# A change to a kernel

A Trainium2 kernel in Tile. Each change is traced through the code before it is run; then its result is given, and at the end why.

## The inputs

The reference program's inputs, by name, type and shape:

~~~text
x: float32 [64, 64, 256]
ctx_1024: float32 [64, 256, 256]
mask_BxS2_bf0: bool [64, 256]
L0_xattn_Wq: float32 [256, 256]
L0_xattn_bq: float32 [256]
L0_xattn_Wk: float32 [256, 256]
L0_xattn_bk: float32 [256]
L0_xattn_Wv: float32 [256, 256]
L0_xattn_bv: float32 [256]
L0_xattn_Wo: float32 [256, 256]
L0_xattn_bo: float32 [256]
L0_attn_Wq: float32 [256, 128]
L0_attn_Wk: float32 [256, 128]
L0_attn_Wg1: float32 [256, 16]
L0_attn_Wg2: float32 [16, 128]
L0_attn_Wv: float32 [256, 256]
L0_attn_Wg: float32 [256, 256]
L0_attn_bg: float32 [256]
L0_attn_Wo: float32 [256, 256]
L0_ffn_shared_gate: float32 [256, 704]
L0_ffn_shared_up: float32 [256, 704]
L0_ffn_shared_down: float32 [704, 256]
L0_ffn_routed_gate: float32 [7, 256, 704]
L0_ffn_routed_up: float32 [7, 256, 704]
L0_ffn_routed_down: float32 [7, 704, 256]
L0_ffn_Wr: float32 [256, 7]
L0_ffn_routing_bias: float32 [7]
~~~

## The kernel

This version passes the check below. Parts that the changes do not touch are left out, as marked.

~~~python
from contextlib import ExitStack
import numpy as np
import concourse.bass as bass
import concourse.tile as tile
from concourse import mybir
from concourse._compat import with_exitstack
F32 = mybir.dt.float32
U8 = mybir.dt.uint8
U32 = mybir.dt.uint32
I32 = mybir.dt.int32
F32R = mybir.dt.float32r
BF16 = mybir.dt.bfloat16
AF = mybir.ActivationFunctionType
ALU = mybir.AluOpType
PSUM = bass.MemoryType.PSUM
DRAM = bass.MemoryType.DRAM
P = 128
D = 256
NB = 64
SQ = 64
SK = 256
H = 16
TB = 512
NBLK = NB * SQ // TB
NT = TB // P
BPB = TB // SQ
HID = 704
TT = 384
NTT = TT // P
NTILE = (2 * NB * SQ + 7 * (TT - 1)) // TT
SHARED_FIRST = 4
WK = 2 * HID
WCOLS = 2 * WK + 6 * D
WCUT = (0, WK, 2 * WK, WCOLS)
EPS = 1e-5
NEG = -float(np.finfo(np.float32).max)
_CONST = [
    ("ident", P), ("rope", 3 * SK), ("causal", SK), ("iota", 8), ("mean", P), ("head", H),
    ("red", P + 8), ("ltri", P), ("tile_no", 64), ("slot_no", P + 1),
]
_AT, _W = {}, 0
# ... lines 42 to 44 left out
def _constants():
    p = np.arange(P)
    c = {}
    c["ident"] = np.eye(P)
    inv = (np.float32(1.0) / np.float32(10000.0) ** (np.arange(0, 16, 2, dtype=np.float32) / np.float32(16))).astype(np.float32)
    t = (np.arange(SK, dtype=np.float32)[None, :] * inv[:, None]).astype(np.float32)
    cos, sin = np.cos(t)[(p // 8) % 8], np.sin(t)[(p // 8) % 8]
    c["rope"] = np.concatenate([-sin, cos, sin], 1)
    i = (p % SQ)[:, None]
    j = np.arange(SK)[None, :]
    c["causal"] = np.where(j - i >= SK - SQ + 1, NEG, 0.0)
    c["iota"] = np.broadcast_to(np.arange(8)[None, :], (P, 8))
    c["mean"] = ((p // 8)[:, None] == (p // 8)[None, :]) / 16.0
    c["head"] = ((p // 8)[:, None] == np.arange(H)[None, :]) / 16.0
    c["red"] = np.arange(P + 8)[None, :] == (p // 8 * 8 + 7)[:, None]
    c["ltri"] = p[:, None] < p[None, :]
    c["tile_no"] = np.broadcast_to(TT * np.arange(64)[None, :], (P, 64))
    c["slot_no"] = np.concatenate([np.broadcast_to(p[None, :], (P, P)), p[:, None]], 1)
    main = np.concatenate([np.asarray(c[n], np.float32).reshape(P, w) for n, w in _CONST], 1)
    return np.ascontiguousarray(main)
@with_exitstack
def perceiver_layer(ctx: ExitStack, tc: tile.TileContext, a: dict, out: bass.AP):
    nc = tc.nc
    x = a["x"]
    keep = ctx.enter_context(tc.tile_pool(name="keep", bufs=1))
    def const(pool, name):
        lo, hi = _AT[name]
        t = pool.tile([P, hi - lo], F32, tag=f"c_{name}", name=f"c_{name}")
        nc.sync.dma_start(t, a["const"][:, lo:hi])
        return t
    def rows(pool, name, k=2):
        src = a[name]
        t = pool.tile([P, k, src.shape[1]], F32, tag=f"w_{name}", name=f"w_{name}")
        nc.sync.dma_start(t, src.rearrange("(k p) n -> p k n", p=P))
        return t
    def column(pool, name):
        t = pool.tile([P, 2], F32, tag=f"v_{name}", name=f"v_{name}")
        nc.sync.dma_start(t, a[name])
        return t
    def spread(pool, name):
        n = a[name].shape[0]
        t = pool.tile([P, n], F32, tag=f"s_{name}", name=f"s_{name}")
        nc.sync.dma_start(t, a[name].unsqueeze(0).to_broadcast([P, n]))
        return t
    ident = const(keep, "ident")
    eps = keep.tile([P, 1], F32, tag="eps", name="eps")
    nc.vector.memset(eps, EPS)
    dr = ctx.enter_context(tc.tile_pool(name="dram", bufs=1, space=DRAM))
    xn_d = dr.tile([NB * SQ, D], F32, tag="xn_d", name="xn_d")
    xs_d = dr.tile([NB * SQ, D], F32, tag="xs_d", name="xs_d")
    tiles = lambda t, lo, n: t[lo * P : (lo + n) * P, :].rearrange("(t p) d -> p t d", p=P)
    NG = NB * SQ // P
    logit = keep.tile([P, NG, 8], F32, tag="logit", name="logit")
    def split(hi, lo, src, eng):
        nc.scalar.copy(hi, src)
        eng.tensor_sub(lo, src, hi.bitcast(F32))
    half = keep.tile([P, NT], F32, tag="half", name="half")
    nc.vector.memset(half, -0.5)
    def layernorm(xb, xn, sb):
        st = sb.tile([P, NT, 6], F32, tag="ln_st", name="ln_st", bufs=2)
        mv = sb.tile([P, NT, 2], F32, tag="ln_mv", name="ln_mv", bufs=2)
        rs = sb.tile([P, NT], F32, tag="ln_rs", name="ln_rs", bufs=2)
        for t in range(NT):
            nc.vector.bn_stats(st[:, t, :], xb[:, t, :])
            nc.vector.bn_aggr(mv[:, t, :], st[:, t, :])
        nc.vector.tensor_scalar_add(rs, mv[:, :, 1], EPS)
        nc.gpsimd.tensor_tensor(rs, rs, half, ALU.pow)
        for t in range(NT):
            nc.vector.tensor_scalar(
                xn[:, t, :], xb[:, t, :], mv[:, t, 0:1], rs[:, t : t + 1], ALU.subtract, ALU.mult
            )
    with ExitStack() as mix:
        cw = mix.enter_context(tc.tile_pool(name="mixw", bufs=1))
        sb = mix.enter_context(tc.tile_pool(name="mix", bufs=1))
        ps = mix.enter_context(tc.tile_pool(name="mixps", bufs=2, space=PSUM))
        dm = mix.enter_context(tc.tile_pool(name="mixdram", bufs=2, space=DRAM))
        def parts(shape, tag, pool=sb, bufs=None):
            kw = {} if bufs is None else {"bufs": bufs}
            return tuple(
                pool.tile(shape, F32R, tag=f"{tag}_{s}", name=f"{tag}_{s}", **kw) for s in "hl"
            )
        def weight(name, k=2):
            n = a[name].shape[1]
            w = parts([P, k, n], f"w_{name}", cw)
            src = a[name].rearrange("(k p) n -> p k n", p=P)
            for i in range(0, k, 2):
                t = sb.tile([P, 2, D], F32, tag="oU", name="w_st", bufs=3)
                s = t[:, :, 0:n]
                nc.sync.dma_start(s, src[:, i : i + 2, :])
                split(w[0][:, i : i + 2, :], w[1][:, i : i + 2, :], s, nc.vector)
            return w
        def project(pt, w, cols, xT):
            i = 0
            for k in range(2):
                for u, v in ((0, 0), (1, 0), (0, 1)):
                    nc.tensor.matmul(pt, w[u][:, k, cols], xT[v][:, k, :], start=(i == 0), stop=(i == 5))
                    i += 1
        def project_rows(pt, xT, cols, w, nk=2):
            i = 0
            for k in range(nk):
                for u, v in ((0, 0), (0, 1), (1, 0)):
                    nc.tensor.matmul(
                        pt, xT[u][:, k, cols], w[v][:, k, :], start=(i == 0), stop=(i == 3 * nk - 1)
                    )
                    i += 1
        xs = {}
        def normed_T(xn, tag):
            parts_ = tag != "l_o"
            if parts_:
                xT = parts([P, 2, TB], tag)
            else:
                xT = sb.tile([P, 2, TB], F32, tag="l_o", name="xT")
            for k in range(2):
                pt = ps.tile([P, TB], F32, tag="l", name="ln_ps", bufs=LB)
                for t in range(NT):
                    nc.tensor.transpose(pt[:, t * P : (t + 1) * P], xn[:, t, k * P : (k + 1) * P], ident)
                if parts_:
                    split(xT[0][:, k, :], xT[1][:, k, :], pt, nc.vector)
                else:
                    nc.scalar.copy(xT[:, k, :], pt)
                yield 1
            return xT
        wq = weight("xa_Wq")
        bq = column(cw, "xa_bq")
        bk = column(cw, "xa_bk")
        rtab = const(cw, "rope")
        KB, LB = 1, 1
        NST = 2
        kst = [cw.tile([P, 8, SK], F32R, tag=f"kst{i}", name=f"kst{i}") for i in range(NST)]
        qst = [cw.tile([P, 8, 2, SQ], F32R, tag=f"qst{i}", name=f"qst{i}") for i in range(NST)]
        for t in kst:
            nc.gpsimd.memset(t.bitcast(F32), 0.0)
        for t in qst:
            nc.gpsimd.memset(t.bitcast(F32), 0.0)
        ctxs, cTs, vs, kds, qds = {}, {}, {}, {}, {}
        def load_ctx(bp):
            t = sb.tile([P, 2, 2 * SK], F32, tag="ctx", name="ctx")
            nc.sync.dma_start(t, a["ctxT"][bp])
            ctxs[bp] = t
        load_ctx(0)
        wk = weight("xa_Wk")
        wv = weight("xa_Wv")
        causal = const(cw, "causal")
        def rope(w, b, xT, n, scale, dst, tag):
            r = TB // n
            T = sb.tile([P, 2, TB], F32, tag="T", name="T", bufs=2)
            t2 = sb.tile([P, 2, TB], F32, tag="t2", name="t2", bufs=2)
            v3 = lambda t: t.rearrange("p (r n) -> p r n", n=n)
            for g, (o, d) in enumerate(((SK, T), (0, t2))):
                pt = ps.tile([P, TB], F32, tag=tag, name="qk_ps", bufs=KB if tag == "kv" else LB)
                project(pt, w, slice(g * P, (g + 1) * P), xT)
                for e in range(2):
                    nc.vector.scalar_tensor_tensor(
                        v3(d[:, e, :]), v3(pt), b[:, g : g + 1],
                        rtab[:, o + e * SK : o + e * SK + n].unsqueeze(1).to_broadcast([P, r, n]),
                        ALU.add, ALU.mult,
                    )
                yield 1
            nc.gpsimd.tensor_add(T, T, t2)
            hi, lo = t2.bitcast(F32R), T.bitcast(F32R)
            nc.scalar.mul(hi, T, scale)
            if scale == 1.0:
                nc.gpsimd.tensor_sub(lo, T, t2)
            else:
                nc.vector.scalar_tensor_tensor(lo, T, scale, t2, ALU.mult, ALU.subtract)
            yield 2
            for i in range(2):
                for par in range(2):
                    nc.sync.dma_start(
                        dst[i][par].rearrange("e r t -> r e t"), (t2, T)[i][par * 64 : par * 64 + 64]
                    )
        def stack(tag):
            return [dm.tile([2, 2, 64, TB], F32, tag=f"{tag}{i}", name=f"{tag}{i}") for i in range(2)]
        def queries(blk):
            xn = sb.tile([P, NT, D], F32, tag="xn", name="xn")
            nc.sync.dma_start(xn, tiles(x, blk * NT, NT))
            yield 2
            layernorm(xn, xn, sb)
            yield 2
            xT = yield from normed_T(xn, "qT")
            qds[blk] = stack("qd")
            yield from rope(wq, bq, xT, SQ, 0.25, qds[blk], "l")
        def keys(bp):
            c = ctxs.pop(bp)
            cT = parts([P, 2, 2 * SK], "ctx", bufs=2)
            cTs[bp] = cT
            for k in range(2):
                split(cT[0][:, k, :], cT[1][:, k, :], c[:, k, :], nc.gpsimd)
            if bp + 1 < NB // 2:
                load_ctx(bp + 1)
            yield 2
            kds[bp] = stack("kd")
            yield from rope(wk, bk, cT, SK, 1.0, kds[bp], "kv")
        def values(bp):
            cT = cTs.pop(bp)
            for b in range(2):
                v = sb.tile([P, 2, 2 * D], F32R, tag="v", name="v", bufs=3)
                vs[2 * bp + b] = v
                pt = ps.tile([P, 2, D], F32, tag="kv", name="v_ps", bufs=KB)
                for c2 in range(2):
                    i = 2 * b + c2
                    project_rows(pt[:, c2, :], cT, slice(i * P, (i + 1) * P), wv)
                v4 = v.rearrange("p c (h s d) -> p c h s d", s=2, d=16)
                p4 = pt.rearrange("p c (h d) -> p c h d", d=16)
                split(v4[:, :, :, 0, :], v4[:, :, :, 1, :], p4, nc.vector)
                yield 4
        sums, outs, probs = {}, {}, {}
        def scores_begin(b):
            blk, r = divmod(b, BPB)
            kd = kds[b // 2]
            ks = kst[b % NST]
            for i, part in enumerate((0, 0, 1)):
                nc.sync.dma_start(
                    ks[32 * i : 32 * i + 32].bitcast(F32),
                    kd[part].rearrange("par e (f n) t -> (par e f) n t", n=8)[
                        :, :, (b % 2) * SK : (b % 2 + 1) * SK
                    ],
                )
            qs = qst[b % NST]
            for i, part in enumerate((0, 1, 0)):
                for par in range(2):
                    nc.sync.dma_start(
                        qs[32 * i + 16 * par : 32 * i + 16 * par + 16, :, par, :].bitcast(F32),
                        qds[blk][part][par].rearrange("e (f n) t -> (e f) n t", n=8)[
                            :, :, r * SQ : (r + 1) * SQ
                        ],
                    )
            pad = sb.tile([P, SK], U8, tag="pad", name="pad", bufs=3)
            nc.sync.dma_start(pad, a["mask"][b : b + 1, :].to_broadcast([P, SK]))
            neg = sb.tile([P, SK], F32, tag="neg", name="neg", bufs=2)
            nc.vector.scalar_tensor_tensor(neg, pad, NEG, causal, ALU.mult, ALU.min)
            if b % 2 == 0:
                sums[b // 2] = sb.tile([P, 8, 2], F32, tag="sm", name="sm", bufs=3)
                outs[b // 2] = sb.tile([P, 4, 2, SQ], F32, tag="oU", name="oU", bufs=3)
            probs[b] = (neg, {})
        def scores_part(b, g):
            neg, prs = probs[b]
            sm = sums[b // 2]
            ks, qs = kst[b % NST], qst[b % NST]
            pt = ps.tile([P, 2, SK], F32, tag="sc", name="sc_ps")
            pr = sb.tile([P, 2, SK], F32, tag="pr", name="pr", bufs=4)
            mx = sb.tile([P, 2], F32, tag="mx", name="mx", bufs=4)
            for i in range(2):
                n = 2 * g + i
                nc.tensor.matmul(
                    pt[:, i, :], qs[:, n].rearrange("p h q -> p (h q)"), ks[:, n, :],
                    start=True, stop=True,
                )
            for i in range(2):
                nc.vector.tensor_tensor_reduce(
                    out=pr[:, i, :], in0=pt[:, i, :], in1=neg, scale=-1.0, scalar=-NEG,
                    op0=ALU.add, op1=ALU.min, accum_out=mx[:, i : i + 1],
                )
            for i in range(2):
                n = 2 * g + i
                nc.scalar.activation(
                    pr[:, i, :], pr[:, i, :], AF.Exp, bias=mx[:, i : i + 1], scale=-1.0,
                    accum_out=sm[:, n, b % 2 : b % 2 + 1],
                )
            prs[g] = pr
        avs, pTs = {}, {}
        def transpose_part(b, g):
            pr = probs[b][1].pop(g)
            pt = ps.tile([P, 2, SK], F32, tag="pt", name="pt_ps")
            for c2 in range(2):
                for i in range(2):
                    nc.tensor.transpose(
                        pt[:, c2, i * P : (i + 1) * P], pr[:, i, c2 * P : (c2 + 1) * P], ident
                    )
            pT = parts([P, 2, SK], "pT", bufs=2)
            split(pT[0], pT[1], pt, nc.vector)
            pTs[b, g] = pT
        def values_part(b, g):
            v, pT = vs[b], pTs.pop((b, g))
            if g % 2 == 0:
                avs[b] = ps.tile([P, 2, SK], F32, tag="av", name="av_ps", bufs=1)
            av = avs[b]
            for c2 in range(2):
                for u in range(2):
                    nc.tensor.matmul(
                        av[:, g % 2, :], v[:, c2, g * P : (g + 1) * P], pT[u][:, c2, :],
                        start=(c2 == 0 and u == 0), stop=(c2 == 1 and u == 1),
                    )
            if g % 2 == 1:
                oU = outs[b // 2]
                for j in range(4):
                    p4 = slice(32 * j, 32 * j + 32)
                    dst, src = oU[p4, g - 1 : g + 1, b % 2, :], av[p4, :, j * SQ : (j + 1) * SQ]
                    if j % 2:
                        nc.vector.tensor_copy(dst, src)
                    else:
                        nc.scalar.copy(dst, src)
        def attention_out(h):
            blk, t = divmod(h, NT)
            if t == 0:
                xs[blk] = sb.tile([P, NT, D], F32, tag="xr", name="xr")
            xb = xs[blk][:, t, :]
            nc.sync.dma_start(xb, x[h * P : (h + 1) * P, :])
            s2 = sums.pop(h).rearrange("p n b -> p (n b)")
            nc.vector.reciprocal(s2, s2)
            pt = ps.tile([P, TB], F32, tag="l", name="sm_ps", bufs=LB)
            nc.tensor.transpose(pt[0:16, 0:P], s2, ident)
            sT = sb.tile([16, P], F32, tag="sT", name="sT")
            nc.scalar.copy(sT, pt[0:16, 0:P])
            sd = dm.tile([2, 16, SQ], F32, tag="sd", name="sd")
            nc.sync.dma_start(sd.rearrange("h n q -> n h q"), sT.rearrange("n (h q) -> n h q", h=2))
            R = sb.tile([P, 4, 2 * SQ], F32, tag="R", name="R")
            for j in range(4):
                src = sd[j % 2].rearrange("(g i b) q -> g i (b q)", i=2, b=2)[:, j // 2, :]
                nc.sync.dma_start(
                    R[32 * j : 32 * j + 32], src.unsqueeze(0).to_broadcast([32, 4, 2 * SQ])
                )
            yield 3
            nc.gpsimd.tensor_add(xb, xb, bo)
            oU = outs.pop(h).rearrange("p g b q -> p g (b q)")
            nc.gpsimd.tensor_mul(oU, oU, R)
            on = parts([P, 4, P], "on")
            split(on[0], on[1], oU, nc.gpsimd)
            yield 2
            pt = ps.tile([P, D], F32, tag="l", name="o_ps", bufs=LB)
            project_rows(pt, on, slice(0, P), wo, 4)
            nc.vector.tensor_tensor(xb, xb, pt, ALU.add)
            nc.sync.dma_start(xs_d[h * P : (h + 1) * P, :], xb)
            if t == NT - 1:
                yield 1
                spawn(linear_attention(blk))
        def linear_attention(blk):
            one = lambda tag, bufs=1, shape=(P, TB): sb.tile(list(shape), F32, tag=tag, name=tag, bufs=bufs)
            psum = lambda: ps.tile([P, TB], F32, tag="l", name="l_ps", bufs=LB)
            two = lambda t: t.unsqueeze(1).to_broadcast([P, 2, TB])
            xn = one("l_gate", 1, (P, NT, D))
            layernorm(xs.pop(blk), xn, sb)
            yield 2
            xT = yield from normed_T(xn, "xT")
            v = one("l_o", 1, (P, 2, TB))
            vd = dm.tile([2, P, TB], F32, tag="vd", name="vd")
            for c in range(2):
# ... lines 382 to 391 left out
            def load_v(i):
                c, e = divmod(2 * i, 8)
                vb = one("l_vb", 2, (P, 2, TB))
                src = vd[c].rearrange("(h e) t -> h e t", e=8)[:, e : e + 2, :]
                nc.sync.dma_start(
                    vb.rearrange("p e t -> p (e t)"),
                    src.rearrange("h e t -> h (e t)").unsqueeze(1).to_broadcast([H, 8, 2 * TB]),
                )
                return vb
# ... lines 401 to 421 left out
            def reduce(i, s):
                nonlocal acc
                for j in range(2):
                    e = (2 * i + j) % 8
                    if e == 0:
                        acc = ps.tile([P, TB], F32, tag="o", name="l_acc", bufs=1)
                    nc.tensor.matmul(
                        acc, red[:, 7 - e : 7 - e + P], s[:, j, :], start=(e == 0), stop=(e == 7)
                    )
                if i % 4 == 3:
                    nc.scalar.copy(o[:, i // 4, :], acc)
# ... lines 433 to 465 left out
            vt = ps.tile([P, NT, H], F32, tag="l", name="var_ps", bufs=LB)
# ... lines 467 to 491 left out
            for h in range(2):
                pt = ps.tile([P, 2, D], F32, tag="l", name="lo_ps", bufs=LB)
# ... lines 494 to 496 left out
                yield 1
            nc.sync.dma_start(tiles(xs_d, blk * NT, NT), xb)
            xn = one("l_gate", 1, (P, NT, D))
            layernorm(xb, xn, sb)
            nc.sync.dma_start(tiles(xn_d, blk * NT, NT), xn)
            yield 1
            xT = yield from normed_T(xn, "l_o")
            pt = ps.tile([P, NT, 8], F32, tag="l", name="r_ps", bufs=LB)
            for t in range(NT):
                for k in range(2):
                    nc.tensor.matmul(
                        pt[:, t, 0:7], xT[:, k, t * P : (t + 1) * P], wr[:, k, :],
                        start=(k == 0), stop=(k == 1),
                    )
            nc.vector.tensor_tensor(
                logit[:, blk * NT : (blk + 1) * NT, 0:7], pt[:, :, 0:7],
                rb.unsqueeze(1).to_broadcast([P, NT, 7]), ALU.mult,
            )
        running, now = [], 0
        def spawn(steps):
            running.append([now, steps])
        def run_due():
            for r in list(running):
                while r[0] <= now:
                    wait = next(r[1], None)
                    if wait is None:
                        running.remove(r)
                        break
                    r[0] += wait
        def run_all(*steps):
            for f in steps:
                for _ in f:
                    pass
        run_all(queries(0), keys(0), values(0), keys(1))
        wo = weight("xa_Wo", 4)
        gwq, gwk, gwv, gwg, gwo = (weight(f"at_{n}") for n in ("Wq", "Wk", "Wv", "Wg", "Wo"))
        gbg = column(cw, "at_bg")
        mean, hmean, red = const(cw, "mean"), const(cw, "head"), const(cw, "red")
        wr = rows(cw, "ff_Wr")
        rb = spread(cw, "ff_rb")
        gw12 = parts([P, 2, P], "w_g12", cw)
        g1 = sb.tile([16, D], F32, tag="oU", name="g1", bufs=3)
        g2 = sb.tile([16, P], F32, tag="oU", name="g2", bufs=3)
        nc.sync.dma_start(g1, a["at_Wg1T"])
        nc.sync.dma_start(g2, a["at_Wg2"])
        pt = ps.tile([P, 2, P], F32, tag="l", name="g12_ps", bufs=LB)
        for k in range(2):
            nc.tensor.matmul(pt[:, k, :], g1[:, k * P : (k + 1) * P], g2, start=True, stop=True)
        split(gw12[0], gw12[1], pt, nc.vector)
        bo = spread(cw, "xa_bo")
        bv = column(cw, "xa_bv")
        wos = sb.tile([P, 2, D], F32, tag="oU", name="w_st", bufs=3)
        nc.sync.dma_start(wos, a["xa_Wo1"].rearrange("(k p) n -> p k n", p=P))
        bvb = sb.tile([P, 2, P], F32, tag="oU", name="bvb", bufs=3)
        nc.vector.tensor_copy(bvb, bv.unsqueeze(2).to_broadcast([P, 2, P]))
        pt = ps.tile([P, D], F32, tag="l", name="bo_ps", bufs=LB)
        for k in range(2):
            nc.tensor.matmul(pt, bvb[:, k, :], wos[:, k, :], start=(k == 0), stop=(k == 1))
        nc.vector.tensor_tensor(bo, bo, pt, ALU.add)
        scores_begin(0)
        for b in range(NB + 1):
            if b + 1 < NB:
                scores_begin(b + 1)
            if b % 2 == 0 and b // 2 + 2 < NB // 2:
                spawn(keys(b // 2 + 2))
            if b % BPB == 3 and b // BPB + 1 < NBLK:
                spawn(queries(b // BPB + 1))
            for g in range(4):
                now += 1
                if b > 0:
                    transpose_part(b - 1, g)
                    if g > 0:
                        values_part(b - 1, g - 1)
                if b < NB:
                    scores_part(b, g)
                if g == 0 and b > 1:
                    values_part(b - 2, 3)
                    if b % 2 == 1:
                        spawn(attention_out((b - 3) // 2))
                if g == 0 and b % 2 == 1 and b // 2 + 1 < NB // 2:
                    spawn(values(b // 2 + 1))
                run_due()
        values_part(NB - 1, 3)
        spawn(attention_out(NB // 2 - 1))
        while running:
            now += 1
            run_due()
    with ExitStack() as moe:
        wp = moe.enter_context(tc.tile_pool(name="moew", bufs=1))
        sb = moe.enter_context(tc.tile_pool(name="moe", bufs=2))
        ps = moe.enter_context(tc.tile_pool(name="moeps", bufs=2, space=PSUM))
        dr = moe.enter_context(tc.tile_pool(name="moedram", bufs=1, space=DRAM))
        y_d = dr.tile([NTILE * TT, D], F32, tag="y_d", name="y_d")
        iota = const(wp, "iota")
        ltri = const(wp, "ltri")
        tile_no = const(wp, "tile_no")
        slot_no = const(wp, "slot_no")
        oh = [wp.tile([P, 7, NG], F32, tag=f"oh{c}", name=f"oh{c}") for c in range(2)]
        score = wp.tile([P, NG, 2], F32, tag="score", name="score")
        def route():
            nc.scalar.activation(logit[:, :, 0:7], logit[:, :, 0:7], AF.Sigmoid)
            nc.vector.memset(logit[:, :, 7:8], -1.0)
            at = sb.tile([P, NG, 2], F32, tag="at", name="at", bufs=1)
            top = sb.tile([P, NG, 8], F32, tag="top", name="top", bufs=1)
            idx = sb.tile([P, NG, 8], U32, tag="idx", name="idx", bufs=1)
            den = sb.tile([P, NG], F32, tag="den", name="den", bufs=1)
# ... lines 603 to 618 left out
        posU = wp.tile([P, 2, NG], U32, tag="posU", name="posU")
        tokU = wp.tile([P, NTILE * TT // P], U32, tag="tokU", name="tokU")
        expI = wp.tile([1, NTILE], I32, tag="expI", name="expI")
        def dispatch():
            route()
            yield
            NE = 7 * NG
            one = lambda tag, shape, dt=F32: sb.tile(shape, dt, tag=tag, name=tag, bufs=1)
# ... lines 627 to 635 left out
            before = ps.tile([P, 7, NG], F32, tag="m", name="d_before")
            nc.tensor.matmul(before.rearrange("p e g -> p (e g)"), ltb, flat, start=True, stop=True)
            tot_ps = ps.tile([P, 7, NG], F32, tag="m", name="d_tot")
# ... lines 639 to 651 left out
            KT = NB * SQ // TT + 1
# ... lines 653 to 691 left out
            NS = NTILE * TT // P
            tok = ps.tile([P, 2, NS], F32, tag="m", name="d_tok")
            for c in range(2):
                for g in range(NG):
                    at_lo = sb.tile([P, P], BF16, tag="d_atlo", name="d_atlo", bufs=4)
                    at_hi = sb.tile([P, 2, NS], BF16, tag="d_athi", name="d_athi", bufs=4)
# ... lines 698 to 719 left out
        def weights(src):
            hi = sb.tile([P, WCOLS], F32R, tag="w_hi", name="w_hi")
            lo = sb.tile([P, WCOLS], F32R, tag="w_lo", name="w_lo")
            st = []
            for i in range(3):
                n = WCUT[i + 1] - WCUT[i]
                t = sb.tile([P, n], F32, tag=f"w_st{i}", name=f"w_st{i}", bufs=1)
                nc.sync.dma_start(t, src[:, WCUT[i] : WCUT[i + 1]])
                st.append(t)
            def split():
                for i in range(3):
                    n = WCUT[i + 1] - WCUT[i]
                    for j in range(2):
                        s = slice(j * (n // 2), (j + 1) * (n // 2))
                        d = slice(WCUT[i] + s.start, WCUT[i] + s.stop)
                        nc.scalar.copy(hi[:, d], st[i][:, s])
                        nc.vector.tensor_sub(lo[:, d], st[i][:, s], hi[:, d].bitcast(F32))
                        yield
            return hi, lo, split()
        def rows_T(r, nt):
            n = nt * P
            xh = sb.tile([P, 2, TT], F32R, tag="xh", name="xh")
            xl = sb.tile([P, 2, TT], F32R, tag="xl", name="xl")
            for k in range(2):
                pt = ps.tile([P, TT], F32, tag="m", name="x_ps")
                for t in range(nt):
                    nc.tensor.transpose(pt[:, t * P : (t + 1) * P], r[t][:, k * P : (k + 1) * P], ident)
                nc.scalar.copy(xh[:, k, 0:n], pt[:, 0:n])
                nc.vector.tensor_sub(xl[:, k, 0:n], pt[:, 0:n], xh[:, k, 0:n].bitcast(F32))
            return xh, xl
        def hidden(w, x, n):
            (wh, wl), (xh, xl) = w, x
            hh = sb.tile([P, 6, TT], F32R, tag="hh", name="hh")
            hl = sb.tile([P, 5, TT], F32R, tag="hl", name="hl")
            def project(pt, at):
                i = 0
                for k in range(2):
                    o = slice(k * WK + at, k * WK + at + P)
                    for a_, b_ in ((wh, xh), (wl, xh), (wh, xl)):
                        nc.tensor.matmul(
                            pt[:, 0:n], a_[:, o], b_[:, k, 0:n], start=(i == 0), stop=(i == 5)
                        )
                        i += 1
            for c in range(5):
                pg = ps.tile([P, TT], F32, tag="pg", name="pg")
                pu = ps.tile([P, TT], F32, tag="pu", name="pu")
                project(pg, c * P)
                project(pu, 640 + c * P)
                h = sb.tile([P, TT], F32, tag="h", name="h")
# ... lines 769 to 773 left out
            pm = ps.tile([P, TT], F32, tag="pg", name="pg")
            project(pm, 1280)
            h = sb.tile([P, TT], F32, tag="h", name="h")
# ... lines 777 to 782 left out
        def down(w, h, nt, sink):
            (wh, wl), (hh, hl) = w, h
            for t0 in range(0, nt, 2):
                m = min(2, nt - t0)
                po = ps.tile([P, 2, D], F32, tag="po", name="po")
# ... lines 788 to 798 left out
        def finish(g, m, y):
            xb = sb.tile([P, 2, D], F32, tag="xb", name="xb", bufs=3)
            nc.sync.dma_start(xb[:, 0:m, :], tiles(xs_d, g, m))
            nc.vector.tensor_tensor(xb[:, 0:m, :], xb[:, 0:m, :], y, ALU.add)
            for i in range(m):
                for c in range(2):
                    yg = sb.tile([P, D], F32, tag="yg", name="yg", bufs=6)
# ... lines 806 to 813 left out
        def shared_tile(t0, nt, first):
            r = sb.tile([P, NTT, D], F32, tag="rows", name="rows", bufs=2)
            nc.sync.dma_start(r[:, 0:nt, :], tiles(xn_d, t0, nt))
            def sink(t, m, po):
                if first:
                    ys = wp.tile([P, 2, D], F32, tag=f"ys{t0 + t}", name="ys")
                    nc.scalar.copy(ys[:, 0:m, :], po[:, 0:m, :])
                    early.append((t0 + t, m, ys[:, 0:m, :]))
                else:
                    finish(t0 + t, m, po[:, 0:m, :])
            return [r[:, t, :] for t in range(nt)], sink
        early = []
        def routed_tile(i):
            r = sb.tile([P, NTT, D], F32, tag="rows", name="rows", bufs=2)
# ... lines 828 to 833 left out
            y = sb.tile([P, NTT, D], F32, tag="y", name="y")
            def sink(t, m, po):
                nc.scalar.copy(y[:, t : t + m, :], po[:, 0:m, :])
                if t + m == NTT:
                    nc.sync.dma_start(
                        y_d[i * TT : (i + 1) * TT, :].rearrange("(t p) d -> p t d", p=P), y
                    )
# ... lines 841 to 848 left out
        def load_weights(j):
            kind, x, _ = jobs[j]
            if kind == "s":
                return weights(a["ff_shared"])
            e = nc.sync.value_load(expI[0:1, x : x + 1], min_val=0, max_val=6)
            return weights(a["ff_routed"][bass.ds(e, 1)].rearrange("o p f -> p (o f)"))
        def load_rows(j):
            kind, x, _ = jobs[j]
            return shared_tile(*x, j < len(first)) if kind == "s" else routed_tile(x)
        side = dispatch()
# ... lines 859 to 896 left out
def _laid_out(v):
    f = {k: np.asarray(t) for k, t in v.items()}
    eo = lambda t: t.reshape(-1, 8, 2, 8, 2).transpose(0, 4, 2, 3, 1).reshape(-1, D)
    he = lambda t: t.reshape(-1, H, 2, 8).transpose(0, 2, 1, 3).reshape(-1, D)
    col = lambda t: t.reshape(2, P).T
    def expert(g, u, d):
        n = g.shape[0]
        gu = np.concatenate([g[:, :, :640], u[:, :, :640], u[:, :, 640:], g[:, :, 640:]], 2)
        gu = gu.reshape(n, 2, P, WK).transpose(0, 2, 1, 3).reshape(n, P, 2 * WK)
        d = np.concatenate([d, d[:, 640:]], 1).reshape(n, 6, P, D).transpose(0, 2, 1, 3)
        return np.concatenate([gu, d.reshape(n, P, 6 * D)], 2)
    L = {
        "x": f["x"].reshape(NB * SQ, D),
        "ctxT": f["ctx_1024"].reshape(NB // 2, 2 * SK, 2, P).transpose(0, 3, 2, 1),
        "mask": f["mask_BxS2_bf0"],
        "xa_Wq": eo(f["L0_xattn_Wq"]), "xa_bq": col(eo(f["L0_xattn_bq"])),
        "xa_Wk": eo(f["L0_xattn_Wk"]), "xa_bk": col(eo(f["L0_xattn_bk"])),
        "xa_Wv": f["L0_xattn_Wv"], "xa_bv": col(f["L0_xattn_bv"]),
        "xa_Wo1": f["L0_xattn_Wo"], "xa_bo": f["L0_xattn_bo"],
        "xa_Wo": np.repeat(f["L0_xattn_Wo"].reshape(H, 1, 16, D), 2, 1).reshape(2 * D, D),
# ... lines 917 to 926 left out
    }
    L["const"] = _constants()
    return {k: np.ascontiguousarray(t) for k, t in L.items()}
def kernel(**inputs):
    import concourse.bacc as bacc
# ... lines 932 to 934 left out
    for name, t in _laid_out(inputs).items():
        arrays[f"in_{name}"] = t
        aps[name] = nc.dram_tensor(
            f"in_{name}", t.shape, U8 if t.dtype == bool else mybir.dt.from_np(t.dtype), kind="ExternalInput"
        ).ap()
    out = nc.dram_tensor("out_0", (NB * SQ, D), F32, kind="ExternalOutput").ap()
# ... lines 941 to 945 left out
~~~

## The check

Each version is built for the chip and then run in the instruction-level simulator with its race detector on. The run must end, and the outputs must be finite and agree with the reference within bounds. A version can fail by a data race, a semaphore race, a deadlock, NaN or inf, wrong values, a read of memory that it has not written, or a refusal by the build. The simulator fills memory that was never written with NaN and refuses most reads of bytes that still belong to an earlier tile. Tile gives a tile its slot at its first write; tiles of one tag take their slots in the order in which the code first writes them, while other ready work may be reordered; a deadlock over slots is found when the kernel is built. The race detector takes semaphore waits and drains, with what follows from them, as order. Queue order serves between TensorE's matmuls and transposes, except in the row-tile case below; on another engine it does not order a compute instruction's write after an earlier compute instruction's read, whatever the distance. It also counts as data races, when nothing orders them, two engines on one PSUM bank and 32-partition quadrant, reads included; two matmuls from different row tiles of one tiling mode into one bank and quadrant; and two Pool instructions in which different Q7 cores both read or both write the same 16 partitions, the cores being counted from each operand's start partition. A wait on an engine's compute instruction covers its earlier compute instructions. Most reads of SBUF or PSUM bytes last written under another tensor's name are refused, padding included.

## Change 1, to the kernel above

~~~diff
--- before.py
+++ after.py
@@ -33,9 +33,9 @@
 WCOLS = 2 * WK + 6 * D
 WCUT = (0, WK, 2 * WK, WCOLS)
 EPS = 1e-5
-NEG = -float(np.finfo(np.float32).max)
+NEG = -(2.0 ** 127)
 _CONST = [
-    ("ident", P), ("rope", 3 * SK), ("causal", SK), ("iota", 8), ("mean", P), ("head", H),
+    ("ident", P), ("rope", 3 * SK), ("causal", SK), ("causT", SQ), ("iota", 8), ("mean", P), ("head", H),
     ("red", P + 8), ("ltri", P), ("tile_no", 64), ("slot_no", P + 1),
 ]
 _AT, _W = {}, 0
@@ -53,6 +53,7 @@
     i = (p % SQ)[:, None]
     j = np.arange(SK)[None, :]
     c["causal"] = np.where(j - i >= SK - SQ + 1, NEG, 0.0)
+    c["causT"] = c["causal"][0:SQ, P:].T
     c["iota"] = np.broadcast_to(np.arange(8)[None, :], (P, 8))
     c["mean"] = ((p // 8)[:, None] == (p // 8)[None, :]) / 16.0
     c["head"] = ((p // 8)[:, None] == np.arange(H)[None, :]) / 16.0
@@ -168,12 +169,13 @@
         bq = column(cw, "xa_bq")
         bk = column(cw, "xa_bk")
         rtab = const(cw, "rope")
-        KB, LB = 1, 1
-        NST = 2
+        KB, LB, SB, PB, EB = 1, 1, 2, 2, 4
+        NST = 3
+        KA, KC = 96, 98
         kst = [cw.tile([P, 8, SK], F32R, tag=f"kst{i}", name=f"kst{i}") for i in range(NST)]
         qst = [cw.tile([P, 8, 2, SQ], F32R, tag=f"qst{i}", name=f"qst{i}") for i in range(NST)]
         for t in kst:
-            nc.gpsimd.memset(t.bitcast(F32), 0.0)
+            nc.gpsimd.memset(t[96:98].bitcast(F32), 1.0)
         for t in qst:
             nc.gpsimd.memset(t.bitcast(F32), 0.0)
         ctxs, cTs, vs, kds, qds = {}, {}, {}, {}, {}
@@ -185,6 +187,21 @@
         wk = weight("xa_Wk")
         wv = weight("xa_Wv")
         causal = const(cw, "causal")
+        padT = cw.tile([P, 2, NB], F32, tag="padT", name="padT")
+        m8 = sb.tile([NB, SK], U8, tag="pad", name="m8", bufs=3)
+        nc.sync.dma_start(m8, a["mask"])
+        mf = sb.tile([NB, SK], F32, tag="neg", name="mf", bufs=2)
+        nc.vector.tensor_copy(mf, m8)
+        pt = ps.tile([P, 2, NB], F32, tag="kv", name="pad_ps", bufs=1)
+        for c in range(2):
+            nc.tensor.transpose(pt[:, c, :], mf[:, c * P : (c + 1) * P], ident[0:NB, 0:NB])
+        nc.vector.tensor_copy(padT, pt)
+        open_ = cw.tile([P, NB], F32, tag="open", name="open")
+        nc.vector.tensor_scalar(open_, padT[:, 1, :], -1.0, 1.0, ALU.mult, ALU.add)
+        nc.vector.tensor_scalar_mul(padT, padT, NEG)
+        causT = const(cw, "causT")
+        ident_r = cw.tile([P, P], F32R, tag="ident_r", name="ident_r")
+        nc.vector.tensor_copy(ident_r, ident)
         def rope(w, b, xT, n, scale, dst, tag):
             r = TB // n
             T = sb.tile([P, 2, TB], F32, tag="T", name="T", bufs=2)
@@ -213,8 +230,10 @@
                     nc.sync.dma_start(
                         dst[i][par].rearrange("e r t -> r e t"), (t2, T)[i][par * 64 : par * 64 + 64]
                     )
-        def stack(tag):
-            return [dm.tile([2, 2, 64, TB], F32, tag=f"{tag}{i}", name=f"{tag}{i}") for i in range(2)]
+        def stack(tag, bufs=2):
+            return [
+                dm.tile([2, 2, 64, TB], F32, tag=f"{tag}{i}", name=f"{tag}{i}", bufs=bufs) for i in range(2)
+            ]
         def queries(blk):
             xn = sb.tile([P, NT, D], F32, tag="xn", name="xn")
             nc.sync.dma_start(xn, tiles(x, blk * NT, NT))
@@ -222,7 +241,7 @@
             layernorm(xn, xn, sb)
             yield 2
             xT = yield from normed_T(xn, "qT")
-            qds[blk] = stack("qd")
+            qds[blk] = stack("qd", 3)
             yield from rope(wq, bq, xT, SQ, 0.25, qds[blk], "l")
         def keys(bp):
             c = ctxs.pop(bp)
@@ -238,17 +257,20 @@
         def values(bp):
             cT = cTs.pop(bp)
             for b in range(2):
-                v = sb.tile([P, 2, 2 * D], F32R, tag="v", name="v", bufs=3)
+                v = vst[(2 * bp + b) % NV]
                 vs[2 * bp + b] = v
                 pt = ps.tile([P, 2, D], F32, tag="kv", name="v_ps", bufs=KB)
                 for c2 in range(2):
                     i = 2 * b + c2
                     project_rows(pt[:, c2, :], cT, slice(i * P, (i + 1) * P), wv)
-                v4 = v.rearrange("p c (h s d) -> p c h s d", s=2, d=16)
-                p4 = pt.rearrange("p c (h d) -> p c h d", d=16)
-                split(v4[:, :, :, 0, :], v4[:, :, :, 1, :], p4, nc.vector)
+                nc.scalar.copy(v[:, :, :, 0:32], pt.rearrange("p c (n d) -> p c n d", d=32))
                 yield 4
-        sums, outs, probs = {}, {}, {}
+        NV = 4
+        vst = [cw.tile([P, 2, 8, 33], F32, tag=f"vst{i}", name=f"vst{i}") for i in range(NV)]
+        for t in vst:
+            nc.gpsimd.memset(t[:, :, :, 32:33], 1.0)
+        negs, mxs = {}, {}
+        outs, exps, avs = {}, {}, {}
         def scores_begin(b):
             blk, r = divmod(b, BPB)
             kd = kds[b // 2]
@@ -273,96 +295,93 @@
             nc.sync.dma_start(pad, a["mask"][b : b + 1, :].to_broadcast([P, SK]))
             neg = sb.tile([P, SK], F32, tag="neg", name="neg", bufs=2)
             nc.vector.scalar_tensor_tensor(neg, pad, NEG, causal, ALU.mult, ALU.min)
-            if b % 2 == 0:
-                sums[b // 2] = sb.tile([P, 8, 2], F32, tag="sm", name="sm", bufs=3)
-                outs[b // 2] = sb.tile([P, 4, 2, SQ], F32, tag="oU", name="oU", bufs=3)
-            probs[b] = (neg, {})
-        def scores_part(b, g):
-            neg, prs = probs[b]
-            sm = sums[b // 2]
+            cz = sb.tile([P, SQ], F32R, tag="cz", name="cz", bufs=3)
+            nc.scalar.mul(cz, causT, open_[:, b : b + 1])
+            mx = sb.tile([P, 8], F32, tag="mx", name="mx", bufs=2)
+            negs[b], mxs[b] = (neg, cz), mx
+        def maxima(b, g):
+            neg, mx = negs[b][0], mxs[b]
             ks, qs = kst[b % NST], qst[b % NST]
-            pt = ps.tile([P, 2, SK], F32, tag="sc", name="sc_ps")
-            pr = sb.tile([P, 2, SK], F32, tag="pr", name="pr", bufs=4)
-            mx = sb.tile([P, 2], F32, tag="mx", name="mx", bufs=4)
+            pt = ps.tile([P, 2, SK], F32, tag="sc", name="sc_ps", bufs=SB)
             for i in range(2):
                 n = 2 * g + i
                 nc.tensor.matmul(
-                    pt[:, i, :], qs[:, n].rearrange("p h q -> p (h q)"), ks[:, n, :],
+                    pt[:, i, :], qs[0:KA, n].rearrange("p h q -> p (h q)"), ks[0:KA, n, :],
                     start=True, stop=True,
                 )
             for i in range(2):
+                n = 2 * g + i
+                junk = sb.tile([P, SK], F32, tag="junk", name="junk", bufs=2)
                 nc.vector.tensor_tensor_reduce(
-                    out=pr[:, i, :], in0=pt[:, i, :], in1=neg, scale=-1.0, scalar=-NEG,
-                    op0=ALU.add, op1=ALU.min, accum_out=mx[:, i : i + 1],
+                    out=junk, in0=pt[:, i, :], in1=neg, scale=-1.0, scalar=-NEG,
+                    op0=ALU.add, op1=ALU.min, accum_out=mx[:, n : n + 1],
                 )
-            for i in range(2):
-                n = 2 * g + i
-                nc.scalar.activation(
-                    pr[:, i, :], pr[:, i, :], AF.Exp, bias=mx[:, i : i + 1], scale=-1.0,
-                    accum_out=sm[:, n, b % 2 : b % 2 + 1],
+        def maxima_rows(b):
+            pt = ps.tile([8, P], F32, tag="sc", name="mx_ps", bufs=SB)
+            nc.tensor.transpose(pt, mxs.pop(b), ident)
+            mT = sb.tile([8, 2, P], F32R, tag="mT", name="mT", bufs=2)
+            split(mT[:, 0, :], mT[:, 1, :], pt, nc.vector)
+            nc.sync.dma_start(
+                qst[b % NST][KA:KC].rearrange("s n h q -> s n (h q)").bitcast(F32),
+                mT.rearrange("n s q -> s n q").bitcast(F32),
+            )
+        def exponentials(b, half, c2):
+            ks, qs, cz = kst[b % NST], qst[b % NST], negs[b][1]
+            pt = ps.tile([P, 4, P], F32, tag="pt", name="pt_ps", bufs=PB)
+            for i in range(4):
+                n = 4 * half + i
+                nc.tensor.matmul(
+                    pt[:, i, :], ks[0:KC, n, c2 * P : (c2 + 1) * P],
+                    qs[0:KC, n].rearrange("p h q -> p (h q)"), start=True, stop=(c2 == 0),
                 )
-            prs[g] = pr
-        avs, pTs = {}, {}
-        def transpose_part(b, g):
-            pr = probs[b][1].pop(g)
-            pt = ps.tile([P, 2, SK], F32, tag="pt", name="pt_ps")
-            for c2 in range(2):
-                for i in range(2):
-                    nc.tensor.transpose(
-                        pt[:, c2, i * P : (i + 1) * P], pr[:, i, c2 * P : (c2 + 1) * P], ident
-                    )
-            pT = parts([P, 2, SK], "pT", bufs=2)
-            split(pT[0], pT[1], pt, nc.vector)
-            pTs[b, g] = pT
-        def values_part(b, g):
-            v, pT = vs[b], pTs.pop((b, g))
-            if g % 2 == 0:
-                avs[b] = ps.tile([P, 2, SK], F32, tag="av", name="av_ps", bufs=1)
-            av = avs[b]
-            for c2 in range(2):
-                for u in range(2):
+                if c2 == 1:
                     nc.tensor.matmul(
-                        av[:, g % 2, :], v[:, c2, g * P : (g + 1) * P], pT[u][:, c2, :],
-                        start=(c2 == 0 and u == 0), stop=(c2 == 1 and u == 1),
-                    )
-            if g % 2 == 1:
-                oU = outs[b // 2]
-                for j in range(4):
-                    p4 = slice(32 * j, 32 * j + 32)
-                    dst, src = oU[p4, g - 1 : g + 1, b % 2, :], av[p4, :, j * SQ : (j + 1) * SQ]
-                    if j % 2:
-                        nc.vector.tensor_copy(dst, src)
-                    else:
-                        nc.scalar.copy(dst, src)
+                        pt[:, i, :].rearrange("p (h q) -> p h q", h=2), ident_r,
+                        cz.unsqueeze(1).to_broadcast([P, 2, SQ]), start=False, stop=True,
+                    )
+            e = sb.tile([P, 4, P], F32, tag="pr", name="pr", bufs=EB)
+            nc.scalar.activation(e, pt, AF.Exp, bias=padT[:, c2, b : b + 1])
+            exps[b, half, c2] = e
+        def values_part(b, half):
+            v = vs[b]
+            e = [exps.pop((b, half, c2)) for c2 in range(2)]
+            if half == 0:
+                avs[b] = ps.tile([P, 8, 33], F32, tag="av", name="av_ps", bufs=1)
+            for i in range(4):
+                n = 4 * half + i
+                for c2 in range(2):
+                    nc.tensor.matmul(
+                        avs[b][:, n, :], e[c2][:, i, :], v[:, c2, n, :], start=(c2 == 0), stop=(c2 == 1)
+                    )
+        def values_over_sums(b):
+            av = avs.pop(b)
+            if b % 2 == 0:
+                outs[b // 2] = sb.tile([P, 8, 2, 16], F32, tag="ot", name="ot", bufs=3)
+            rc = sb.tile([P, 8], F32, tag="rc", name="rc", bufs=2)
+            nc.vector.reciprocal(rc, av[:, :, 32])
+            for h in range(2):
+                p = slice(64 * h, 64 * h + 64)
+                nc.vector.tensor_tensor(
+                    outs[b // 2][64 * (b % 2) : 64 * (b % 2) + 64, :, h, :],
+                    av[p, :, 16 * h : 16 * h + 16],
+                    rc[p].unsqueeze(2).to_broadcast([64, 8, 16]), ALU.mult,
+                )
         def attention_out(h):
             blk, t = divmod(h, NT)
             if t == 0:
                 xs[blk] = sb.tile([P, NT, D], F32, tag="xr", name="xr")
             xb = xs[blk][:, t, :]
             nc.sync.dma_start(xb, x[h * P : (h + 1) * P, :])
-            s2 = sums.pop(h).rearrange("p n b -> p (n b)")
-            nc.vector.reciprocal(s2, s2)
-            pt = ps.tile([P, TB], F32, tag="l", name="sm_ps", bufs=LB)
-            nc.tensor.transpose(pt[0:16, 0:P], s2, ident)
-            sT = sb.tile([16, P], F32, tag="sT", name="sT")
-            nc.scalar.copy(sT, pt[0:16, 0:P])
-            sd = dm.tile([2, 16, SQ], F32, tag="sd", name="sd")
-            nc.sync.dma_start(sd.rearrange("h n q -> n h q"), sT.rearrange("n (h q) -> n h q", h=2))
-            R = sb.tile([P, 4, 2 * SQ], F32, tag="R", name="R")
-            for j in range(4):
-                src = sd[j % 2].rearrange("(g i b) q -> g i (b q)", i=2, b=2)[:, j // 2, :]
-                nc.sync.dma_start(
-                    R[32 * j : 32 * j + 32], src.unsqueeze(0).to_broadcast([32, 4, 2 * SQ])
-                )
-            yield 3
             nc.gpsimd.tensor_add(xb, xb, bo)
-            oU = outs.pop(h).rearrange("p g b q -> p g (b q)")
-            nc.gpsimd.tensor_mul(oU, oU, R)
-            on = parts([P, 4, P], "on")
-            split(on[0], on[1], oU, nc.gpsimd)
-            yield 2
+            ot = outs.pop(h).rearrange("p n h d -> p (n h d)")
+            pt = ps.tile([P, 2, P], F32, tag="l", name="oT_ps", bufs=LB)
+            for k in range(2):
+                nc.tensor.transpose(pt[:, k, :], ot[:, k * P : (k + 1) * P], ident)
+            on = parts([P, 2, P], "on")
+            split(on[0], on[1], pt, nc.vector)
+            yield 1
             pt = ps.tile([P, D], F32, tag="l", name="o_ps", bufs=LB)
-            project_rows(pt, on, slice(0, P), wo, 4)
+            project_rows(pt, on, slice(0, P), wo)
             nc.vector.tensor_tensor(xb, xb, pt, ALU.add)
             nc.sync.dma_start(xs_d[h * P : (h + 1) * P, :], xb)
             if t == NT - 1:
@@ -512,9 +531,9 @@
                 logit[:, blk * NT : (blk + 1) * NT, 0:7], pt[:, :, 0:7],
                 rb.unsqueeze(1).to_broadcast([P, NT, 7]), ALU.mult,
             )
-        running, now = [], 0
+        running, now = [], -2
         def spawn(steps):
-            running.append([now, steps])
+            running.append([max(now, 0), steps])
         def run_due():
             for r in list(running):
                 while r[0] <= now:
@@ -527,8 +546,9 @@
             for f in steps:
                 for _ in f:
                     pass
-        run_all(queries(0), keys(0), values(0), keys(1))
-        wo = weight("xa_Wo", 4)
+        run_all(queries(0), keys(0))
+        KS, QS = 12, 20
+        wo = weight("xa_Wo")
         gwq, gwk, gwv, gwg, gwo = (weight(f"at_{n}") for n in ("Wq", "Wk", "Wv", "Wg", "Wo"))
         gbg = column(cw, "at_bg")
         mean, hmean, red = const(cw, "mean"), const(cw, "head"), const(cw, "red")
@@ -546,7 +566,7 @@
         bo = spread(cw, "xa_bo")
         bv = column(cw, "xa_bv")
         wos = sb.tile([P, 2, D], F32, tag="oU", name="w_st", bufs=3)
-        nc.sync.dma_start(wos, a["xa_Wo1"].rearrange("(k p) n -> p k n", p=P))
+        nc.sync.dma_start(wos, a["xa_Wo"].rearrange("(k p) n -> p k n", p=P))
         bvb = sb.tile([P, 2, P], F32, tag="oU", name="bvb", bufs=3)
         nc.vector.tensor_copy(bvb, bv.unsqueeze(2).to_broadcast([P, 2, P]))
         pt = ps.tile([P, D], F32, tag="l", name="bo_ps", bufs=LB)
@@ -554,30 +574,34 @@
             nc.tensor.matmul(pt, bvb[:, k, :], wos[:, k, :], start=(k == 0), stop=(k == 1))
         nc.vector.tensor_tensor(bo, bo, pt, ALU.add)
         scores_begin(0)
-        for b in range(NB + 1):
-            if b + 1 < NB:
+        spawn(keys(1))
+        spawn(values(0))
+        for now in range(4 * NB + 11):
+            b, g = divmod(now, 4)
+            c, k = divmod(now - 6, 4)
+            if now >= 8 and k % 2 == 0:
+                d, part = (c, 0) if k == 2 else (c - 1, 1)
+                if 0 <= d < NB:
+                    values_part(d, part)
+                    if part == 1:
+                        values_over_sums(d)
+                        if d % 2 == 1:
+                            spawn(attention_out(d // 2))
+            if 0 <= c < NB:
+                exponentials(c, k // 2, k % 2)
+            if b < NB:
+                maxima(b, g)
+                if g == 3:
+                    maxima_rows(b)
+            if g == 2 and b + 1 < NB:
                 scores_begin(b + 1)
-            if b % 2 == 0 and b // 2 + 2 < NB // 2:
-                spawn(keys(b // 2 + 2))
-            if b % BPB == 3 and b // BPB + 1 < NBLK:
-                spawn(queries(b // BPB + 1))
-            for g in range(4):
-                now += 1
-                if b > 0:
-                    transpose_part(b - 1, g)
-                    if g > 0:
-                        values_part(b - 1, g - 1)
-                if b < NB:
-                    scores_part(b, g)
-                if g == 0 and b > 1:
-                    values_part(b - 2, 3)
-                    if b % 2 == 1:
-                        spawn(attention_out((b - 3) // 2))
-                if g == 0 and b % 2 == 1 and b // 2 + 1 < NB // 2:
-                    spawn(values(b // 2 + 1))
-                run_due()
-        values_part(NB - 1, 3)
-        spawn(attention_out(NB // 2 - 1))
+            if (now + 2) % 8 == 0 and (now + 2) // 8 < NB // 2:
+                spawn(values((now + 2) // 8))
+            if (now + KS) % 8 == 0 and 1 < (now + KS) // 8 < NB // 2:
+                spawn(keys((now + KS) // 8))
+            if (now + QS) % 32 == 0 and 0 < (now + QS) // 32 < NBLK:
+                spawn(queries((now + QS) // 32))
+            run_due()
         while running:
             now += 1
             run_due()
@@ -912,8 +936,7 @@
         "xa_Wq": eo(f["L0_xattn_Wq"]), "xa_bq": col(eo(f["L0_xattn_bq"])),
         "xa_Wk": eo(f["L0_xattn_Wk"]), "xa_bk": col(eo(f["L0_xattn_bk"])),
         "xa_Wv": f["L0_xattn_Wv"], "xa_bv": col(f["L0_xattn_bv"]),
-        "xa_Wo1": f["L0_xattn_Wo"], "xa_bo": f["L0_xattn_bo"],
-        "xa_Wo": np.repeat(f["L0_xattn_Wo"].reshape(H, 1, 16, D), 2, 1).reshape(2 * D, D),
+        "xa_Wo": f["L0_xattn_Wo"], "xa_bo": f["L0_xattn_bo"],
         "at_Wq": f["L0_attn_Wq"], "at_Wk": f["L0_attn_Wk"],
         "at_Wg1T": f["L0_attn_Wg1"].T, "at_Wg2": f["L0_attn_Wg2"],
         "at_Wv": he(f["L0_attn_Wv"]), "at_Wg": he(f["L0_attn_Wg"]),
~~~

### Trace

1. The diff, in order.
   - NEG becomes -2^127.
   - `causT` is a new [128, 64] constant.
   - NST is 3. The kst memset shrinks to rows 96:98 with value 1.0.
   - padT, open_, causT and ident_r are new in cw. m8 and mf borrow tags pad and neg. pad_ps borrows tag kv.
   - `stack` takes bufs: 3 for qd, 2 for kd.
   - v moves to four vst tiles [P,2,8,33] in F32.
   - scores_part, transpose_part and the old values_part give way to maxima, maxima_rows, exponentials, a new values_part and values_over_sums.
   - attention_out loses sd and R, and projects two chunks.
   - now starts at -2, and spawn uses `max(now, 0)`. keys(1) leaves run_all and is spawned, as is values(0). The main loop becomes `for now in range(4 * NB + 11)`.
   - xa_Wo is no longer repeated.

2. causT: `c["causal"][0:SQ, P:].T` is [64,128] transposed, so [128,64], matching width SQ. The causal term is nonzero for j - i >= 193, hence j >= 193, so only chunk c2 = 1 needs it. `stop=(c2 == 0)` and the second matmul under c2 == 1 agree with that.

3. Do the exponents stay right on fully masked rows? The running minimum is -max. For such a row it is 2^127, so hi = 2^127 and lo = 0. The matmul adds S, which vanishes beside 2^127, and then either cz or padT subtracts 2^127. open_ is 1 - pad, so both never apply to one key. The result is exp(0), as in the reference scheme. On an ordinary row a masked key gives exp(-2^127) = 0. No NaN arises.

4. kst rows: the three DMAs in scores_begin fill rows 0 to 95, and the memset fills 96 and 97. Maxima reads 0:96, exponentials 0:98. qst is zeroed whole, and rows 96:98 come from maxima_rows. Every row has a writer.

5. PSUM banks: l 1, kv 1, sc 2, pt 2, av 1, o 1, in all 8. The av tile is 8*33*4 = 1056 bytes, and pt is 4*128*4 = 2048 bytes, each within one bank. Groups in one bank run one after another: each region finishes before the next start clears the bits, and finished data stays, as the Trainium skill's PSUM page states.

6. The maxima_rows DMA reads `mT.rearrange("n s q -> s n q")`. mT is [8, 2, P] with n on partitions, so the source's leading dim is s (a step inside the partition) and its second dim steps partitions. The other SBUF sides here, such as `sT.rearrange("n (h q) -> n h q", h=2)` in the removed block, keep the partition first. The Trainium skill's DMA page says that an SBUF-side pattern whose non-leading dim steps whole partitions builds and mis-addresses, applying the step inside one partition's row, and that the plain transposed form may be rejected. So this access is suspect. Whether this builder reorders or refuses it is not shown, so it stays a possible fault.

7. Slot reuse. kst slot of b+1 is rewritten at now = 4b+2. The last exponentials of b-2 run at 6 + 4(b-2) + 3 = 4b+1, one trip earlier. The vst slot of batch 4 is rewritten by values(2), spawned at now = 14. values_part(0, 1) was at 10. Slot 1 is rewritten at 18, and values_part(1, 1) was at 14. exps: (0,0,0) at 6 and (0,0,1) at 7 are popped at 8; four buffers suffice. These close.

8. values_over_sums: inputs av[p] and rc[p] both start at partition 64h, one in PSUM, one in SBUF. The output starts at 64*(b%2). One PSUM tensor input only, so it is legal for VectorE. For odd b the second half of outs is filled before `spawn(attention_out(d // 2))`.

9. queries(1): `(now + 20) % 32 == 0` with quotient 1 gives now = 12. Its waits are 2, 2, 1, 1, then rope's 1, 1, 2, so the qds writes come at 22. scores_begin(8) is at 4*7+2 = 30. That closes.

10. keys(2): `(now + 12) % 8 == 0` with quotient 2 gives now = 4. Waits are `yield 2` in keys, `yield 1` twice in rope's g loop, then `yield 2`; sum 6. The stores to kds[2] are traced at 10. scores_begin(4) is at 14. The steady state has margin 4.

11. keys(1) does not follow that formula. The quotient test is `1 < (now + KS) // 8`, and it is spawned before the loop, with start `max(-2, 0)` = 0. Trip by trip, each in run_due at the end of the body:
    - now 0: the split of c; next 2.
    - now 2: `kds[bp] = stack("kd")`, project g = 0; next 3.
    - now 3: g = 1; next 4.
    - now 4: tensor_add, hi and lo; next 6.
    - now 6: `nc.sync.dma_start(dst[i][par]...)`.

12. Who reads kds[1] first? `if g == 2 and b + 1 < NB: scores_begin(b + 1)`. At now = 6, divmod(6, 4) = (1, 2), so scores_begin(2) runs, with `kd = kds[b // 2]` = kds[1]. This line stands above `run_due()` in the body. So the three loads `kd[part]...[:, :, 0:256]` into kst[2] are traced before any store into that DRAM tile. The dictionary entry exists since now = 2, so Python raises nothing.

13. Could dependency tracking repair it? Dependencies follow traced order: the later stores become writes after reads, not producers. At the first read no instruction has written this kd tile, under this name. Its first write lies after the read, and keys(0) wrote only kds[0]. So the load takes unwritten bytes, or is refused for that reason. Previously keys(1) was drained by run_all before the loop, and that is what the diff removed.

14. values(0), also spawned: its first step at now 0 reads cTs[0] from the drained keys(0), and values_part(0, 0) is at 8. Batch 1 is written at 4, before keys(2), which stands later in running, takes the ctx buffer. This one closes.

15. Weighing: the unwritten read of kds[1] in scores_begin(2) is fixed by traced order and met on every schedule. The transposed SBUF source in maxima_rows comes earlier but is only possible; if mis-addressed it too would read bytes outside mT, and if the builder rejects it the failure would be a refusal. The forecast is a read of never-written memory.

Verdict before the run: it reads memory that it has not written, or goes out of bounds (chance of passing: 4 in 100).

### Result

The version was refused by the build.

~~~text
ValueError: I-416: neuron-cc cannot compile the DMA traced at kernel.py:324. Its source access pattern on mT_413 is [[128, 2], [256, 8], [1, 128]] ([step, count] in elements, after Bass reshaped it to match the other side), starting at element 0. Dim 0 has a step of 128, but dim 0 on SB visits partitions, which are 256 elements apart in this tensor. To stay inside one partition, make that partition dim 0 with a count of 1 and put the steps in later dims, for example tile[p : p + 1, :].rearrange("o (a b) -> o a b", b=...). To visit several partitions, step a multiple of 256 elements, or issue one DMA for each step of dim 0.
  line 966, in kernel: r = run_bass_kernel_spmd(nc, [arrays], core_ids=[0])
~~~

## Trying a fix

Step 6 found it: in `maxima_rows`, the message's source steps 128 (s) and 256 (n, one partition) put s in dim 0 on SB. A partition-first source is needed; a DRAM tile can then be read s first. Steps 11 to 13's unwritten `kds[1]` is mended too.

~~~diff
--- before.py
+++ after.py
@@ -176,5 +176,5 @@
         qst = [cw.tile([P, 8, 2, SQ], F32R, tag=f"qst{i}", name=f"qst{i}") for i in range(NST)]
         for t in kst:
-            nc.gpsimd.memset(t[96:98].bitcast(F32), 1.0)
+            nc.vector.memset(t[96:98].bitcast(F32), 1.0)
         for t in qst:
             nc.gpsimd.memset(t.bitcast(F32), 0.0)
@@ -322,7 +322,9 @@
             mT = sb.tile([8, 2, P], F32R, tag="mT", name="mT", bufs=2)
             split(mT[:, 0, :], mT[:, 1, :], pt, nc.vector)
+            md = dm.tile([8, 2, P], F32, tag="md", name="md")
+            nc.sync.dma_start(md[:], mT.bitcast(F32))
             nc.sync.dma_start(
                 qst[b % NST][KA:KC].rearrange("s n h q -> s n (h q)").bitcast(F32),
-                mT.rearrange("n s q -> s n q").bitcast(F32),
+                md.rearrange("n s q -> s n q"),
             )
         def exponentials(b, half, c2):
@@ -547,5 +549,5 @@
                 for _ in f:
                     pass
-        run_all(queries(0), keys(0))
+        run_all(queries(0), keys(0), keys(1))
         KS, QS = 12, 20
         wo = weight("xa_Wo")
@@ -575,5 +577,4 @@
         nc.vector.tensor_tensor(bo, bo, pt, ALU.add)
         scores_begin(0)
-        spawn(keys(1))
         spawn(values(0))
         for now in range(4 * NB + 11):
~~~

Both SBUF sides now lead with partitions, and `kds[1]` is stored before `scores_begin(2)` reads it. A possible third risk is avoided: Pool's memset of `t[96:98]` counts cores from partition 96, so core 0 would write partitions that core 6 writes in the `qst` memsets, a race if nothing orders them; VectorE has no such cores. The two ctx slots still suffice, since `values(0)` finishes before `keys(2)` writes at now 4. Numerical bounds and other hidden faults remain the main risk. Chance of passing: 77 in 100.

The patched version passed the check.

The run confirms that the whole patch passes the check; the patched version was not run on a chip. The patch cures the fault: on both SBUF sides dim 0 now steps whole partitions and no later dim does. It gives up the direct store, for a round trip through DRAM, and the tracing of `keys(1)` among the first trips. The `run_all` and `nc.vector.memset` hunks were not tested alone, so neither is proven necessary.

## Why change 1 failed

The rule that decides the case comes from the message: dim 0 of an SBUF side visits partitions, so where its count is above 1, a step from element 0 that is shorter than one partition row, as here 128 of 256 elements, is refused. The Trainium skill's DMA page gives the ground: the partition is taken from dim 0 alone. Before the change, the `sT` store kept n first on SBUF and left the permutation to `sd.rearrange("h n q -> n h q")` in DRAM.

On a chip. The build refuses this version, so no program exists and nothing reaches a chip.

The trace in hindsight. Step 6 found the right line and stated the partition rule, then closed with "it stays a possible fault" and never wrote the pattern out in numbers. Step 15 went wrong by ranking it below the read of `kds[1]`. Step 6 had itself named the plain transposed form as one that may be rejected, so a refusal was the supported forecast, and a build refusal comes before any simulated read.

The second fault, in steps 11 to 13, recounts correctly from the order of the code. That it would fail as forecast is likely, but no run met it: the build refused the version first. The patched version does not have it, since `run_all(queries(0), keys(0), keys(1))` drains `keys(1)` before the loop.

To carry over. When a change adds a DMA whose SBUF side is rearranged, write out its [step, count] list: if dim 0 has a count above 1 and, from element 0, a step shorter than one partition row, as with a transposed "n s q -> s n q" source, expect the build to refuse it, and rank that above any fault that needs a running program.
